# A change to a kernel

A Trainium2 kernel in raw Bass. Each change is traced through the code before it is run; then its result is given, and at the end why.

## The inputs

From the reference program:

~~~python
kernel_name = 'mk_xattn_ffn_d4_seqx_r8_79cab8'
~~~

The reference program's inputs, by name, type and shape:

~~~text
x: float32 [2, 512, 128]
ctx_1024: float32 [2, 77, 128]
mask_Bx1x1xS2_ik0: int32 [2, 1, 1, 77]
mask_1x1xSxS2_fk0: float32 [1, 1, 512, 77]
mask_Bx1xS2_ik1: int32 [2, 1, 77]
L0_xattn_fc_w: float32 [128, 128]
L0_xattn_fc_b: float32 [128]
L0_ffn_W1: float32 [512, 128]
L0_ffn_b1: float32 [512]
L0_ffn_W2: float32 [128, 512]
L0_ffn_b2: float32 [128]
L1_xattn_Wq: float32 [128, 1024]
L1_xattn_bq: float32 [1024]
L1_xattn_Wk: float32 [128, 1024]
L1_xattn_bk: float32 [1024]
L1_xattn_Wv: float32 [128, 1024]
L1_xattn_bv: float32 [1024]
L1_xattn_Wo: float32 [1024, 128]
L1_xattn_bo: float32 [128]
L1_ffn_gate_w: float32 [512, 128]
L1_ffn_up_w: float32 [512, 128]
L1_ffn_down_w: float32 [128, 512]
L1_ffn_s_in: float32 [1]
L1_ffn_s_in_down: float32 [1]
L2_xattn_Wq: float32 [128, 128]
L2_xattn_bq: float32 [128]
L2_xattn_Wk: float32 [128, 128]
L2_xattn_bk: float32 [128]
L2_xattn_Wv: float32 [128, 128]
L2_xattn_bv: float32 [128]
L2_xattn_Wp: float32 [128, 128]
L2_xattn_bp: float32 [128]
L2_ffn_ln1_w: float32 [4, 128]
L2_ffn_ln2_w: float32 [4, 128]
L2_ffn_wq: float32 [4, 128, 1024]
L2_ffn_wk: float32 [4, 128, 256]
L2_ffn_wv: float32 [4, 128, 256]
L2_ffn_wo: float32 [4, 1024, 128]
L2_ffn_wr: float32 [4, 128, 8]
L2_ffn_wg: float32 [4, 8, 128, 256]
L2_ffn_wu: float32 [4, 8, 128, 256]
L2_ffn_wd: float32 [4, 8, 256, 128]
L3_ffn_gate_w: float32 [8, 128]
L3_ffn_w1: float32 [8, 512, 128]
L3_ffn_w2: float32 [8, 128, 512]
L3_ffn_w3: float32 [8, 512, 128]
~~~

## The kernel

This version passes the check below. Parts that the changes do not touch are left out, as marked.

~~~python
from contextlib import ExitStack
import numpy as np
import concourse.bass as bass
from concourse import mybir
F32 = mybir.dt.float32
BF16 = mybir.dt.bfloat16
F32R = mybir.dt.float32r
U32 = mybir.dt.uint32
I32 = mybir.dt.int32
ALU = mybir.AluOpType
ACT = mybir.ActivationFunctionType
AX = mybir.AxisListType
P = 128
NB, S = 2, 512
TPH = S // P
NT = NB * TPH
SC = 77
NH = 16
HK = NH * SC
NCH = -(-HK // P)
LASTCH = HK - (NCH - 1) * P
HPB = 6
L = 4
NG = 4
HD = 64
NE = 8
FF2 = 256
FF3 = 512
FF = 512
EPS = 1e-5
BLOCK = 16
AW = dict(q=0, qs=256, k=512, ks=640, v=768)
AW_COLS = 832
UNITS = NB * 2 * TPH * 2
ALL = NG * UNITS
AHEAD = 4
SLOTS = 5
ITEMS = 13
def transformer_program(nc, a, out):
    with ExitStack() as ctx:
        def sb(name, shape, dt=F32):
            return ctx.enter_context(nc.sbuf_tensor(name, shape, dt))
        def sem(name):
            return ctx.enter_context(nc.semaphore(name))
        psum = ctx.enter_context(nc.psum_tensor("psum", [P, 8, 512], F32))
        scores3 = psum[:, 0:3, :]
        bank = [psum[:, i, :] for i in range(8)]
        first = ExitStack()
        def early(name, shape, dt=F32):
            return first.enter_context(nc.sbuf_tensor(name, shape, dt))
# ... lines 51 to 55 left out
        mask2_f = early("mask2_f", [P, TPH, SC])
        mask2 = early("mask2", [P, TPH, SC])
        xb = early("xb", [P, NT, P])
        v1 = early("v1", [SC, NB, 1024])
        wq_bf = early("wq_bf", [P, 3, 512], BF16)
        first.close()
        x_high, x_low = (sb(f"x_{part}", [P, NT * P], F32R) for part in ("high", "low"))
        aw_high, aw_low = (sb(f"aw_{part}", [P, 768], F32R) for part in ("high", "low"))
        w_high, w_low = (sb(f"w_{part}", [P, 2, 2 * FF3], F32R) for part in ("high", "low"))
        y = sb("y", [P, NT, P])
        ident = sb("ident", [P, P])
        ident_bf = sb("ident_bf", [P, P], BF16)
        causal_bf = sb("causal_bf", [P, P], BF16)
        head_of_feature = sb("head_of_feature", [P, NH])
        half_power = sb("half_power", [P, TPH])
        rope = sb("rope", [P, 4, S])
        expert_id = sb("expert_id", [P, NT, NE])
        expert_id_i = sb("expert_id_i", [P, NT, NE], I32)
        ctxT = sb("ctxT", [P, NB, SC])
        ctxR = sb("ctxR", [SC, NB, P])
        bias_row = sb("bias_row", [P, 4, P])
        fcw = sb("fcw", [P, P])
        b1c = sb("b1c", [P, 4])
        wide = sb("wide", [P, 5, 1024])
        l1wq, l1wk, l1wv, l1bv = wide[:, 0, :], wide[:, 1, :], wide[:, 2, :], wide[:, 4, :]
# ... lines 81 to 96 left out
        xn = sb("xn", [P, NT, P])
# ... lines 98 to 111 left out
        ohead = sb("ohead", [P, 8, S])
        ohalf = sb("ohalf", [P, S])
# ... lines 114 to 130 left out
        xqT_bf, hq_bf, hqT_bf, xq_bf = levels[:, 6:8, :], levels[:, 8:10, :], levels[:, 10:12, :], levels[:, 12, :]
        sgate, hid = ohead[:, 0:2, :], ohead[:, 2:4, :]
        aw = wide[:, 0, 0:AW_COLS]
        wo_sb = wide[:, 1, :].rearrange("p (j n) -> p j n", j=8)
        stream = wide[:, 2:5, :].rearrange("p a n -> p (a n)")
        qT, kT = (qbig[:, 4 * i:4 * i + 4, :].rearrange("p (i j) n -> p i j n", i=2) for i in range(2))
        old_values = valB[:, :, :, :].rearrange("p c b n -> p (c b n)")
        vG = old_values[:, 0:2 * NT * HD].rearrange("p (i t d) -> p i t d", i=2, t=NT)
        acc = old_values[:, 1024:2048].rearrange("p (t d) -> p t d", t=NT)
        rope_c, rope_s = (keyB[:, i, :, :].rearrange("p h k -> p (h k)")[:, 0:2 * S].rearrange("p (i n) -> p i n", i=2)
                          for i in range(2))
        pbuf = ohead[:, 0:SLOTS, :]
        pT = probs[:, :, 0:2 * S].rearrange("p i (e n) -> p i e n", e=2)
        oT2 = big[:, :].rearrange("p (j n) -> p j n", j=8)
        sil = ohead[:, 0:2, :]
        hmo2 = ohead[:, 2:6, :].rearrange("p (h c) n -> p h c n", h=2)
        hmo3 = big[:, 0:4096].rearrange("p (h c n) -> p h c n", h=2, c=4)
        weighted = ohead[:, 6:8, :]
        negmax = sb("negmax", [P, AHEAD])
        psums = sb("psums", [P, SLOTS])
        precs = sb("precs", [P, SLOTS])
        start = sb("start", [P, 10])
        sq_sum = sb("sq_sum", [P, NT])
        logits = sb("logits", [P, NT, NE])
        top = sb("top", [P, NT, NE])
# ... lines 156 to 177 left out
        w_sums, gamma_full, gamma_ready = sem("weight_sums"), sem("gamma_full"), sem("gamma_ready")
        keys_cleared = sem("keys_cleared")
        tr1_full, pT1_ready, av1_full, oT1_ready = (sem(n) for n in ("probs1T_full", "probs1T_ready", "values1_full", "out1_ready"))
        wmax_ready, gmax_ready, wq_ready, wT_full, wT_ready = (sem(n) for n in ("wmax_ready", "gmax_ready", "wq_ready", "wT_full", "wT_ready"))
        xq_ready, xqT_full, xqT_ready = sem("xq_ready"), sem("xqT_full"), sem("xqT_ready")
        gu_full, silu_done, hid_done, hq_ready, hqT_full, hqT_ready = (sem(n) for n in ("gate_up_full", "silu_done", "hid_done", "hq_ready", "hqT_full", "hqT_ready"))
        ld_aw, ld_wo = sem("ld_attn_w"), sem("ld_wo")
        ld_mw = [sem(f"ld_expert_w_slot{k}") for k in range(2)]
        ld_mw3 = [sem(f"ld_expert3_w_slot{k}") for k in range(2)]
        sq_ready, rms_rstd, rms_xn, rms_tp, rms_xT = (sem(n) for n in ("squares_ready", "rms_rstd", "rms_xn", "rms_tp", "rms_xT"))
        y_sum, y_ready = sem("y_sum"), sem("y_ready")
        item_full, item_read, v_ready, rope_out = (sem(n) for n in ("item_full", "item_read", "v_ready", "rope_out"))
        s2_full, max_done, exp2_done, rec2_done, normed = (sem(n) for n in ("s2_full", "max_done", "exp2_done", "rec2_done", "normed"))
        tr2_full, pT2_ready, o2_full, o2_ready, ao_full = (sem(n) for n in ("tr2_full", "pT2_ready", "o2_full", "o2_ready", "attn_out_full"))
        lg_full, top_gap, top_exp, link_r = sem("logits_full"), sem("top_gap"), sem("top_exp"), sem("link_router")
        moe2 = {n: sem(n + "2") for n in ("w_high", "w_low", "up_full", "silu", "h_mul", "down_full", "weighted", "acc_done")}
        moe3 = {n: sem(n + "3") for n in ("w_high", "w_low", "up_full", "silu", "h_mul", "down_full", "weighted", "acc_done")}
        sc3_full, sc3_shift, exp3, pn3, tr3, pT3_ready = (sem(n) for n in ("sc3_full", "sc3_shift", "exp3", "pn3", "tr3_full", "pT3_ready"))
        xh_ready, xl_ready, awh_ready, awl_ready = (sem(n) for n in ("x_high", "x_low", "aw_high", "aw_low"))
        stored = sem("stored")
        class Link:
            def __init__(self, eng, s, base=0):
                self.eng, self.s, self.base, self.n = eng, s, base, 0
            def __call__(self, ins):
                ins.then_inc(self.s, 1)
                self.n += 1
                self.eng.wait_ge(self.s, self.base + self.n)
        def tile_probs(u):
            if u % 3 < 2:
                return probs[:, u % 3, :]
            spare = rope[:, :, :] if u // NT == 1 else qbig[:, 2:4, :]
            return spare.rearrange("p a n -> p (a n)")[:, 0:HK]
        def half(t, h):
            return t[:, TPH * h:TPH * (h + 1), :]
        def tok(n):
            return slice(n * P, (n + 1) * P)
        def three_banks(n_banks):
            if n_banks == 2:
                return scores3[:, 0:2, 0:HPB * SC].rearrange("p b (h k) -> p b h k", k=SC)
            return scores3[:, 2, 0:4 * SC].rearrange("p (h k) -> p h k", k=SC)
        QUERY_TILES = (3, 1, 2, 0)
        def unit(u):
            j = u % UNITS
            return u // UNITS, j // 16, (j // 8) % 2, QUERY_TILES[(j // 2) % TPH], j % 2
        def keys_of(u):
            return P * (unit(u)[3] + 1)
        def item_after(u):
            g, j = divmod(u, UNITS)
            for i in range(ITEMS):
                if g + 1 < NG and j == 5 + i * 20 // (ITEMS - 1):
                    return g + 1, i
            return None
        block = ctx.enter_context(nc.Block())
        @block.sync
        def _(sp):
            sp.dma_start(x[:, :, :], a["x"].rearrange("b (t p) d -> p (b t) d", p=P)).then_inc(ld_x, 16)
            sp.dma_start(ctxT[:, :, :], a["ctxT"]).then_inc(ld_c, 16)
            sp.dma_start(ctxR[:, :, :], a["ctxR"]).then_inc(ld_c, 16)
            sp.dma_start(mask0_i[:, :, :], a["mask0"].partition_broadcast(P)).then_inc(ld_0, 16)
# ... lines 237 to 273 left out
                    sp.wait_ge(moe3["down_full"], ex * 2 + 1)
                    sp.dma_start(stream[:, k * 1536:(k + 1) * 1536], a["expert3_w"][ex]).then_inc(ld_mw3[k], 16)
            sp.wait_ge(x_updated, 16)
            sp.dma_start(out.rearrange("b (t p) d -> p (b t) d", p=P), x[:, :, :]).then_inc(stored, 16)
            sp.wait_ge(stored, 16)
        @block.gpsimd
        def _(pool):
            link = Link(pool, link_p)
            link(pool.memset(ident[:, :], 0.0))
            link(pool.affine_select(out=ident[:, :], in_=ident[:, :], compare_op=ALU.not_equal, fill=1.0,
                                    base=0, pattern=[[-1, P]], channel_multiplier=1))
            pool.tensor_copy(ident_bf[:, :], ident[:, :])
            pool.tensor_copy(spread[:, :, :], ident[0:SC, 0:SC].unsqueeze(1).broadcast_to([SC, NH, SC]))
            link(pool.memset(head_of_feature[:, :], 1.0))
            link(pool.affine_select(out=head_of_feature[:, :], in_=head_of_feature[:, :], compare_op=ALU.is_ge,
                                    fill=0.0, base=0, pattern=[[-8, NH]], channel_multiplier=1))
            link(pool.affine_select(out=head_of_feature[:, :], in_=head_of_feature[:, :], compare_op=ALU.is_ge,
                                    fill=0.0, base=7, pattern=[[8, NH]], channel_multiplier=-1))
            link(pool.memset(head_of_pair[:, :, :], 1.0))
            link(pool.affine_select(out=head_of_pair[:, :, :], in_=head_of_pair[:, :, :], compare_op=ALU.is_ge,
                                    fill=0.0, base=0, pattern=[[P, NCH], [-SC, NH]], channel_multiplier=1))
            link(pool.affine_select(out=head_of_pair[:, :, :], in_=head_of_pair[:, :, :], compare_op=ALU.is_ge,
                                    fill=0.0, base=SC - 1, pattern=[[-P, NCH], [SC, NH]], channel_multiplier=-1))
            pool.memset(ones[:, :], 1.0)
            link(pool.memset(causal_bf[:, :], 0.0))
# ... lines 299 to 308 left out
            def rsqrt(k, h, link):
                pool.wait_ge(ln_stats, k)
                cols = slice(TPH * h, TPH * (h + 1))
                link(pool.tensor_scalar(var_eps[:, cols], mean_var[:, cols, 1], EPS, None, ALU.add))
                pool.tensor_tensor(rstd[:, cols], var_eps[:, cols], half_power[:, :], ALU.pow).then_inc(ln_rstd, 1)
            def add_bias(k, n, h):
                if k >= 2:
                    pool.wait_ge(x_updated, k - 1)
                else:
                    pool.wait_ge(ld_x, 16)
                pool.tensor_tensor(half(xb, h), half(x, h),
                                   bias_row[:, n, :].unsqueeze(1).broadcast_to([P, TPH, P]),
                                   ALU.add).then_inc(biased, 1)
            def norm_probs(u):
                pool.wait_ge(rec_done, u + 1)
                pr = tile_probs(u).rearrange("p (h k) -> p h k", k=SC)
                pool.tensor_tensor(pr, pr, rowrec[:, u % 3, :].unsqueeze(2).broadcast_to([P, NH, SC]),
                                   ALU.mult).then_inc(pn_done, 1)
# ... lines 327 to 329 left out
            def attend(block, row, u0):
                for h in range(NB):
                    add_bias(2 * block + h if block < 4 else 8 + h, row, h)
                for u in range(NT):
                    norm_probs(u0 + u)
                    if u == TPH + 1:
                        rsqrt(2 * block + 3, 0, link)
                rsqrt(2 * block + 4, 1, link)
# ... lines 338 to 350 left out
            def rms_rsqrt(n, h):
                pool.wait_ge(sq_ready, n + 1)
                cols = slice(TPH * h, TPH * (h + 1))
                pool.tensor_tensor(rstd[:, cols], var_eps[:, cols], half_power[:, :], ALU.pow).then_inc(rms_rstd, 1)
            def gather_experts(m, base):
                for k in range(2):
                    for h in range(NB):
                        pool.wait_ge(m["weighted"], (base + k) * 2 + h + 1)
                        pool.tensor_tensor(half(acc, h), half(acc, h),
                                           weighted[:, h, :].rearrange("p (t d) -> p t d", t=TPH), ALU.add)\
                            .then_inc(m["acc_done"], 1)
            with pool.Fori(0, L) as l:
                for h in range(NB):
                    rms_rsqrt(l * 4 + h, h)
                for u in range(ALL):
                    n = keys_of(u)
                    pool.wait_ge(rec2_done, l * ALL + u + 1)
                    pool.tensor_tensor(pbuf[:, u % SLOTS, 0:n], pbuf[:, u % SLOTS, 0:n],
                                       precs[:, u % SLOTS:u % SLOTS + 1].broadcast_to([P, n]), ALU.mult)\
                        .then_inc(normed, 1)
                for h in range(NB):
                    rms_rsqrt(l * 4 + 2 + h, h)
                with pool.Fori(0, NE // 2) as ee:
                    gather_experts(moe2, l * NE + ee * 2)
            for h in range(NB):
                rsqrt(13 + h, h, link)
            for h in range(NB):
                rsqrt(15 + h, h, link)
            with pool.Fori(0, NE // 2) as ee:
                gather_experts(moe3, ee * 2)
        @block.tensor
        def _(pe):
            def to_features(k, h):
                pe.wait_ge(xn_ready, k if k <= 6 else k + 2 if k <= 8 else k + 4)
                if k >= 2:
                    pe.wait_ge(xnT_ready, k - 1)
                for t in range(TPH):
                    mm = pe.transpose(bank[7][:, tok(t)], xn[:, TPH * h + t, :], ident[:, :])
                mm.then_inc(tp_full, 1)
            def spread_values(src, n):
                flat = spread[:, :, :].rearrange("k h j -> k (h j)")
                for c in range(NCH):
                    rows = P if c < NCH - 1 else LASTCH
                    o = bank[3 + c % 4][0:rows, 0:NB * P]
                    if n + c >= 4:
                        pe.wait_ge(prep_free, n + c - 3)
                    pe.matmul(o, flat[:, c * P:c * P + rows], src[:, :, :].rearrange("k b d -> k (b d)"),
                              start=True, stop=True).then_inc(prep_full, 1)
            def score_tile(u, lhs):
                if u >= 1:
                    pe.wait_ge(s_free, u)
                for n, (h0, nh) in enumerate(((0, HPB), (HPB, HPB), (2 * HPB, NH - 2 * HPB))):
                    mm = pe.matmul(bank[n][:, 0:nh * SC], lhs[0],
                                   lhs[1][:, h0:h0 + nh, :].rearrange("p h k -> p (h k)"), start=True, stop=True)
                mm.then_inc(s_full, 1)
            def turn_probs(u, n):
                pe.wait_ge(pn_done, u + 1)
                if n >= 1:
                    pe.wait_ge(pT_ready, n)
                for c in range(NCH):
                    rows = P if c < NCH - 1 else LASTCH
                    mm = pe.transpose(bank[3 + c // 4][0:rows, tok(c % 4)], tile_probs(u)[:, c * P:c * P + rows],
                                      ident[:, :])
                mm.then_inc(tr_full, 1)
            def attend(u0, n0, k, w, first_half):
                def scored(u):
                    if u % TPH == 0:
                        first_half(u // TPH)
                    score_tile(u0 + u, (qsrc[:, tok(u)], keyB[:, u // TPH, :, :]))
# ... lines 420 to 443 left out
            pe.wait_ge(w_sums, 1)
            pe.matmul(bank[7][:, 0:2], ones[:, :], wsum[:, :], start=True, stop=True).then_inc(gamma_full, 1)
            pe.wait_ge(gamma_ready, 1)
            qsrc = xnT
# ... lines 448 to 452 left out
            for h in range(NB):
# ... lines 454 to 458 left out
                for c in range(4):
                    if h == 1:
                        pe.wait_ge(h_ready, c + 1)
                    pe.matmul(bank[c], w1T[:, tok(c)], xnT[:, h * S:(h + 1) * S],
                              start=True, stop=True).then_inc(h_full, 1)
            for h in range(NB):
                for c in range(4):
# ... lines 466 to 473 left out
            for n in range(12):
# ... lines 475 to 478 left out
                if n < 8:
                    pe.matmul(bank[n % 4][:, 0:NB * SC], l1wk[:, tok(n)], ctxT[:, :, :].rearrange("p b k -> p (b k)"),
                              start=True, stop=True).then_inc(prep_full, 1)
                else:
                    b, m = divmod(n - 8, 2)
                    pe.matmul(bank[n % 4][0:SC, :], ctxT[:, b, :], l1wv[:, m * 512:(m + 1) * 512],
                              start=True, stop=True).then_inc(prep_full, 1)
            def queries(h, j, b, first_free):
                first_free()
                pe.matmul(bank[b], l1wq[:, tok(j)], xnT[:, h * S:(h + 1) * S],
                          start=True, stop=True).then_inc(q_full, 1)
            for h in range(NB):
                to_features(5 + h, h)
            pe.wait_ge(prep_free, P1 + 12)
            pe.wait_ge(xnT_ready, 5)
            for j in range(8):
                queries(0, j, 3 + j % 4, lambda: pe.wait_ge(q_ready, j - 3) if j >= 4 else pe.wait_ge(x_updated, 4))
            def scored(n):
                h, t = divmod(n, TPH)
# ... lines 498 to 510 left out
            for n in range(NT):
# ... lines 512 to 515 left out
                for r in range(4):
                    R = 4 * n + r
# ... lines 518 to 554 left out
            def turn_input(h):
                pe.wait_ge(xq_ready, h + 1)
                if h == 0:
                    pe.wait_ge(x_updated, 6)
                else:
                    pe.wait_ge(xqT_ready, h)
                for t in range(TPH):
                    mm = pe.transpose(bank[7].bitcast(BF16)[:, tok(t)], xq_bf[:, tok(t)], ident_bf[:, :])
                mm.then_inc(xqT_full, 1)
            def gate_up(n):
                h, t = divmod(n, TPH)
                if t == 0:
                    pe.wait_ge(xqT_ready, h + 1)
                if n >= 2:
                    pe.wait_ge(hid_done, n // 2)
                pe.matmul(bank[n % 2], xqT_bf[:, h, tok(t)], wT_bf[:, 0, :], start=True, stop=True)
                pe.matmul(bank[2 + n % 2], xqT_bf[:, h, tok(t)], wT_bf[:, 1, :],
                          start=True, stop=True).then_inc(gu_full, 1)
            def down(n):
                h, t = divmod(n, TPH)
# ... lines 575 to 600 left out
            pe.matmul(bank[0][:, 0:NB * SC], l2w[:, 1, :], ctxT[:, :, :].rearrange("p b k -> p (b k)"),
                      start=True, stop=True).then_inc(prep_full, 1)
            for b in range(NB):
                mm = pe.matmul(bank[1][0:SC, tok(b)], ctxT[:, b, :], l2w[:, 2, :], start=True, stop=True)
# ... lines 605 to 611 left out
            for h in range(NB):
                pe.wait_ge(xnT_ready, 7 + h)
                pe.matmul(bank[h], l2w[:, 0, :], xnT[:, h * S:(h + 1) * S],
                          start=True, stop=True).then_inc(q_full, 1)
            pe.wait_ge(prep_free, P2 + 2 + NCH)
            pe.wait_ge(q_ready, 18)
            attend(2 * NT, NT, 8, l2w[:, 3, :], lambda h: None)
            def rms_features(n, h):
                pe.wait_ge(rms_xn, n + 1)
                if h == 1:
                    pe.wait_ge(rms_xT, n)
                for t in range(TPH):
                    mm = pe.transpose(bank[7][:, tok(t)], xn[:, TPH * h + t, :], ident[:, :])
                mm.then_inc(rms_tp, 1)
            def route(w, b):
                for n in range(NT):
                    mm = pe.matmul(bank[b][:, n * NE:(n + 1) * NE], xnT[:, tok(n)], w, start=True, stop=True)
                mm.then_inc(lg_full, 1)
            def experts(m, ld, base, nc_, cols, hbuf):
                F = nc_ * P
# ... lines 632 to 653 left out
            def three_passes(to, w, h):
                high, low = (t[:, h * S:(h + 1) * S] for t in (x_high, x_low))
                pe.matmul(to, w[0], high, start=True, stop=False)
                pe.matmul(to, w[1], high, start=False, stop=False)
                return pe.matmul(to, w[0], low, start=False, stop=True)
            def project(n, i, b, n_banks):
# ... lines 660 to 669 left out
                else:
                    st, swapped = divmod(i - 1, 2)
                    h = st % 2
                    o = AW["ks" if swapped else "k"] if st < 2 else AW["qs" if swapped else "q"] + (st - 2) // 2 * P
                    if i == 1:
                        pe.wait_ge(awl_ready, n + 1)
# ... lines 676 to 678 left out
            with pe.Fori(0, L) as l:
# ... lines 680 to 686 left out
                def scores(u):
                    g, b, p, qt, e = unit(u)
                    n = P * (qt + 1)
                    if u % UNITS == 0:
                        pe.wait_ge(v_ready, l * NG + g + 1)
                        pe.wait_ge(rope_out, (l * NG + g) * 6 + 6)
                    if u >= AHEAD:
                        pe.wait_ge(exp2_done, l * ALL + u - AHEAD + 1)
                    pe.matmul(bank[u % AHEAD][:, 0:n], qT[:, g % 2, p, b * S + qt * P:b * S + (qt + 1) * P],
                              kT[:, g % 2, e, b * S:b * S + n], start=True, stop=False)
                    pe.matmul(bank[u % AHEAD][:, n - P:n], ident_bf[:, :], causal_bf[:, :],
                              start=False, stop=True).then_inc(s2_full, 1)
                def turn(u):
                    g, b, p, qt, e = unit(u)
                    pe.wait_ge(normed, l * ALL + u + 1)
                    if u >= 2:
                        pe.wait_ge(pT2_ready, l * ALL + u - 1)
                    for kb in range(qt + 1):
                        mm = pe.transpose(bank[4 + e][:, tok(kb)], pbuf[:, u % SLOTS, tok(kb)], ident[:, :])
                    mm.then_inc(tr2_full, 1)
                def values(m):
                    g, b, p, qt, _ = unit(2 * m)
                    pe.wait_ge(pT2_ready, l * ALL + 2 * m + 2)
                    if m % TPH == 0 and m > 0:
                        pe.wait_ge(o2_ready, l * (NG * 4) + m // TPH)
                    for kb in range(qt + 1):
                        for e in range(2):
                            mm = pe.matmul(bank[6][64 * e:64 * e + 64, tok(qt)], vG[:, g % 2, TPH * b + kb, :],
                                           pT[:, m % 2, e, tok(kb)], start=(kb == 0), stop=(kb == qt))
                    if m % TPH == TPH - 1:
                        mm.then_inc(o2_full, 1)
                for u in range(AHEAD):
                    scores(u)
                for u in range(ALL):
                    if u + AHEAD < ALL:
                        scores(u + AHEAD)
                    if item_after(u):
                        g, i = item_after(u)
                        project(l * NG + g, i, 7, 1)
                    turn(u)
                    if u % 2 == 1 and u >= 3:
                        values(u // 2 - 1)
                values(ALL // 2 - 1)
                pe.wait_ge(ld_wo, l * 16 + 16)
                pe.wait_ge(exp2_done, (l + 1) * ALL)
                pe.wait_ge(o2_ready, (l + 1) * (NG * 4))
                for h in range(NB):
# ... lines 734 to 769 left out
        def _(act):
            def features_out(k, h):
                act.wait_ge(tp_full, k)
                nc.scalar.copy(xnT[:, h * S:(h + 1) * S], bank[7]).then_inc(xnT_ready, 1)
            def exp_tile(u, scale):
                act.wait_ge(sub_done, u + 1)
                act.wait_ge(s_free, u + 1)
                nc.scalar.activation(tile_probs(u), tile_probs(u), ACT.Exp, scale=scale).then_inc(exp_done, 1)
            def probsT_out(u):
                act.wait_ge(tr_full, u + 1)
                t = u % TPH
                for n, (c0, nch) in enumerate(((0, 4), (4, 4), (8, 1))):
                    nc.scalar.copy(probsT[:, c0:c0 + nch, tok(t)],
                                   bank[3 + n][:, 0:nch * P].rearrange("p (c n) -> p c n", c=nch))
                nc.scalar.copy(probsT[0:LASTCH, NCH - 1, tok(t)], bank[5][0:LASTCH, P:2 * P]).then_inc(pT_ready, 1)
            def attend(u0, n0, scale):
                exp_tile(u0, scale)
                for u in range(NT):
                    if u + 1 < NT:
                        exp_tile(u0 + u + 1, scale)
                    probsT_out(n0 + u)
                    if u % TPH == TPH - 1:
                        act.wait_ge(av_full, (n0 + u + 1) // TPH)
                        nc.scalar.copy(ohalf[:, :], bank[6]).then_inc(oT_ready, 1)
            features_out(1, 0)
            features_out(2, 1)
# ... lines 796 to 806 left out
            def query_out(h, j, b):
                act.wait_ge(q_full, 8 * h + j + 1)
                nc.scalar.activation(qbig[:, j, h * S:(h + 1) * S], bank[b], ACT.Identity,
                                     bias=l1bqk[:, 0, j:j + 1]).then_inc(q_ready, 1)
            for j in range(8):
                query_out(0, j, 3 + j % 4)
            def scored(n):
                exp_tile(NT + n, 0.125)
                if n < TPH:
                    for j in (2 * n, 2 * n + 1):
                        query_out(1, j, 6 + j % 2)
            scored(0)
            for n in range(NT):
                if n + 1 < NT:
                    scored(n + 1)
                for r in range(4):
                    R = 4 * n + r
# ... lines 824 to 826 left out
                if n % TPH == TPH - 1:
                    for j in range(8):
                        act.wait_ge(av1_full, 8 * (n // TPH) + j + 1)
                        nc.scalar.copy(ohead[:, j, :], bank[5 + j % 2]).then_inc(oT1_ready, 1)
            for m in range(3):
                act.wait_ge(wT_full, m + 1)
                nc.scalar.copy(wT_bf[:, m, :], bank[m].bitcast(BF16)[:, 0:512]).then_inc(wT_ready, 1)
            def input_out(h):
                act.wait_ge(xqT_full, h + 1)
                nc.scalar.copy(xqT_bf[:, h, :], bank[7].bitcast(BF16)[:, 0:512]).then_inc(xqT_ready, 1)
# ... lines 837 to 858 left out
            def rms_out(l, which, h):
                n = l * 4 + 2 * which + h
                act.wait_ge(rms_tp, n + 1)
                nc.scalar.activation(xnT[:, h * S:(h + 1) * S], bank[7], ACT.Copy,
                                     scale=ln_now[:, which:which + 1]).then_inc(rms_xT, 1)
                act.wait_ge(rms_xT, n + 1)
                nc.scalar.copy(x_high[:, h * S:(h + 1) * S], xnT[:, h * S:(h + 1) * S]).then_inc(xh_ready, 1)
            def attn_weights_high(n):
                act.wait_ge(ld_aw, n * 16 + 16)
                nc.scalar.copy(aw_high[:, :], aw[:, 0:768]).then_inc(awh_ready, 1)
            def weights_high(m, ld, base, ex, nc_, cols):
                k, F = ex % 2, nc_ * P
                act.wait_ge(ld[k], base * 8 + (ex // 2 + 1) * 16)
                nc.scalar.copy(w_high[:, k, 0:2 * F], stream[:, k * cols:k * cols + 2 * F]).then_inc(m["w_high"], 1)
            def experts(m, ld, base, nc_, cols):
                for ex in range(NE):
                    for i in range(2 * nc_):
                        n = (base + ex) * (2 * nc_) + i
                        act.wait_ge(m["up_full"], n + 1)
                        if i >= 2:
                            act.wait_ge(m["h_mul"], n - 1)
                        nc.scalar.activation(sil[:, i % 2, :], bank[i % 2], ACT.Silu).then_inc(m["silu"], 1)
                    if ex + 1 < NE:
                        weights_high(m, ld, base, ex + 1, nc_, cols)
            def values_in(n, parity, b):
                act.wait_ge(item_full, n * ITEMS + 2)
                nc.scalar.copy(vG[:, parity].rearrange("p t d -> p (t d)"), bank[b]).then_inc(v_ready, 1)
            act.wait_ge(ld_3, 80)
            with act.Fori(0, L) as l:
# ... lines 888 to 891 left out
                def exp_unit(u):
                    n = keys_of(u)
                    act.wait_ge(max_done, l * ALL + u + 1)
                    nc.scalar.activation(pbuf[:, u % SLOTS, 0:n], bank[u % AHEAD][:, 0:n], ACT.Exp,
                                         bias=negmax[:, u % AHEAD:u % AHEAD + 1],
                                         accum_out=psums[:, u % SLOTS:u % SLOTS + 1]).then_inc(exp2_done, 1)
                def out_ready(i):
                    act.wait_ge(o2_full, l * (NG * 4) + i + 1)
                    b = (i // 2) % 2
                    nc.scalar.copy(oT2[:, (i // 4) * 2 + i % 2, b * S:(b + 1) * S], bank[6]).then_inc(o2_ready, 1)
                for u in range(AHEAD):
                    exp_unit(u)
                for u in range(ALL):
                    if u + AHEAD < ALL:
                        exp_unit(u + AHEAD)
                    n = keys_of(u)
                    act.wait_ge(tr2_full, l * ALL + u + 1)
                    nc.scalar.copy(pT[:, (u // 2) % 2, u % 2, 0:n], bank[4 + u % 2][:, 0:n]).then_inc(pT2_ready, 1)
                    if item_after(u) and item_after(u)[1] == 0:
# ... lines 911 to 940 left out
        def _(dve):
            link = Link(dve, link_d)
            def norm_half(k, h, src, dst=xn):
                for t in range(TPH):
                    ins = nc.vector.bn_stats(stats[:, TPH * h + t, :], src[:, TPH * h + t, :])
# ... lines 946 to 956 left out
            def place_values(n):
                for c in range(NCH):
                    rows = P if c < NCH - 1 else LASTCH
                    dve.wait_ge(prep_full, n + c + 1)
                    nc.vector.tensor_tensor(
                        valB[0:rows, c, :, :].rearrange("p b (h d) -> p b h d", h=NH),
                        bank[3 + c % 4][0:rows, 0:NB * P].rearrange("p (b h d) -> p b h d", b=NB, h=NH),
                        head_of_pair[0:rows, c, :].unsqueeze(1).unsqueeze(3).broadcast_to([rows, NB, NH, P // NH]),
                        ALU.mult).then_inc(prep_free, 1)
            def place_keys(src):
                for b in range(NB):
                    ins = nc.vector.tensor_tensor(keyB[:, b, :, :],
                                                  src[:, b, :].unsqueeze(1).broadcast_to([P, NH, SC]),
                                                  head_of_feature[:, :].unsqueeze(2).broadcast_to([P, NH, SC]),
                                                  ALU.mult)
                return ins
            def shift(u, mask):
# ... lines 974 to 986 left out
                nc.vector.tensor_tensor(pr, pr, rowmax[:, u % 3, :].unsqueeze(2).broadcast_to([P, NH, SC]),
                                        ALU.subtract).then_inc(sub_done, 1)
            def shift_unmasked(u):
                dve.wait_ge(s_full, u + 1)
# ... lines 991 to 998 left out
                nc.vector.tensor_tensor(pr2, three_banks(2), m2.unsqueeze(3).broadcast_to([P, 2, HPB, SC]),
                                        ALU.subtract).then_inc(sub_done, 1)
                nc.vector.tensor_tensor(pr[:, 2 * HPB:NH, :], three_banks(1),
                                        m[:, 2 * HPB:NH].unsqueeze(2).broadcast_to([P, NH - 2 * HPB, SC]),
                                        ALU.subtract).then_inc(s_free, 1)
            def nv_scales(src, nb, g, o, link):
                am, s8, magic, rq = (nvb[:, i, o:o + nb] for i in (0, 1, 2, 3))
                link(nc.vector.tensor_reduce(am, src, AX.X, ALU.max, apply_absolute_value=True))
                link(nc.vector.tensor_scalar(am, am, 1.0 / 6.0, gscale[:, g:g + 1], ALU.mult, ALU.mult))
                link(nc.vector.tensor_scalar(am, am, 448.0, None, ALU.min))
                link(nc.vector.tensor_scalar(magic.bitcast(U32), am.bitcast(U32), 0x7F800000, None, ALU.bitwise_and))
                link(nc.vector.tensor_scalar(magic, magic, 2.0 ** -6, 1.5 * 2.0 ** 20, ALU.max, ALU.mult))
                link(nc.vector.tensor_tensor(s8, am, magic, ALU.add))
                link(nc.vector.tensor_tensor(s8, s8, magic, ALU.subtract))
                link(nc.vector.tensor_scalar(rq, s8, grec[:, g:g + 1], 1e-30, ALU.mult, ALU.max))
                link(nc.vector.reciprocal(rq, rq))
                link(nc.vector.tensor_scalar(rq, rq, 1.0 + 2.0 ** -22, None, ALU.mult))
            def nv_elements(dst, src, nb, nvt, link):
                v, m, t = (nvt[:, i, 0:nb * BLOCK].rearrange("p (n b) -> p n b", b=BLOCK) for i in range(3))
                s8, rq = (nvb[:, i, 0:nb].unsqueeze(2).broadcast_to([P, nb, BLOCK]) for i in (1, 3))
                link(nc.vector.tensor_tensor(v, src, rq, ALU.mult))
                link(nc.vector.tensor_scalar(v, v, 6.0, -6.0, ALU.min, ALU.max))
                link(nc.vector.tensor_scalar(m.bitcast(U32), v.bitcast(U32), 0x7F800000, None, ALU.bitwise_and))
                link(nc.vector.tensor_scalar(m, m, 1.0, 1.5 * 2.0 ** 22, ALU.max, ALU.mult))
                link(nc.vector.tensor_tensor(t, v, m, ALU.add))
                link(nc.vector.tensor_tensor(t, t, m, ALU.subtract))
                return nc.vector.tensor_tensor(dst, t, s8, ALU.mult)
            def sums(u):
                dve.wait_ge(exp_done, u + 1)
                link(nc.vector.tensor_reduce(rowsum[:, u % 3, :],
                                             tile_probs(u).rearrange("p (h k) -> p h k", k=SC), AX.X, ALU.add))
                nc.vector.reciprocal(rowrec[:, u % 3, :], rowsum[:, u % 3, :]).then_inc(rec_done, 1)
            def add_out(k, h, b, src):
                dve.wait_ge(y_full, k + 1 if k < 10 else k - 1)
                nc.vector.tensor_tensor(half(x, h), bank[b].rearrange("p (t d) -> p t d", t=TPH), half(src, h),
                                        ALU.add).then_inc(x_updated, 1)
                dve.wait_ge(x_updated, k + 1)
            def attend(block, scored, bank_out, next_dst):
                u0 = NT * (block // 2)
                def finish(h):
                    dve.wait_ge(biased, 2 * block + h + 1 if block < 4 else 7 + h)
                    add_out(2 * block + h, h, bank_out, xb)
                    norm_half(2 * block + 3 + h, h, x, next_dst)
# ... lines 1042 to 1060 left out
            nc.vector.tensor_reduce(wsum[:, 1:2], w2T[:, :, :], AX.XY, ALU.add,
                                    apply_absolute_value=True).then_inc(w_sums, 1)
            dve.wait_ge(gamma_full, 1)
            nc.vector.tensor_scalar(wrec[:, :], bank[7][:, 0:2], 1.0 / (FF * P), EPS, ALU.mult,
# ... lines 1065 to 1067 left out
            ROUND = 1.5 * 2.0 ** 23
# ... lines 1069 to 1113 left out
            def quantise_input(h):
                src = half(xn, h).rearrange("p t (n b) -> p (t n) b", b=BLOCK)
                if h == 1:
                    dve.wait_ge(xqT_full, 1)
                nv_scales(src, 32, 3, 0, link)
                nv_elements(xq_bf[:, :].rearrange("p (n b) -> p n b", b=BLOCK), src, 32, nvt_values, link)\
                    .then_inc(xq_ready, 1)
# ... lines 1121 to 1135 left out
            def add_scaled(k, h):
                dve.wait_ge(y_full, k + 1)
                nc.vector.scalar_tensor_tensor(
                    half(x, h).rearrange("p t d -> p (t d)"), bank[5 + h], alpha[:, 2:3],
                    half(x, h).rearrange("p t d -> p (t d)"), ALU.mult, ALU.add).then_inc(x_updated, 1)
                dve.wait_ge(x_updated, k + 1)
# ... lines 1142 to 1171 left out
            def add_clipped(n, h, src):
                nc.vector.tensor_tensor(half(y, h), half(y, h), src, ALU.add).then_inc(y_sum, 1)
                dve.wait_ge(y_sum, n + 1)
                nc.vector.tensor_scalar(half(y, h), half(y, h), 100.0, -100.0, ALU.min, ALU.max).then_inc(y_ready, 1)
                dve.wait_ge(y_ready, n + 1)
            def one_hot(i, k):
                return nc.vector.tensor_tensor(hot[:, i, :, :], expert_id[:, :, :],
                                               top_f[:, :, k:k + 1].broadcast_to([P, NT, NE]), ALU.is_equal)
# ... lines 1180 to 1192 left out
            def blend(w1, w2, link):
                link(nc.vector.tensor_tensor(hot[:, 2, :, :], hot[:, 2, :, :], w1.unsqueeze(2).broadcast_to([P, NT, NE]), ALU.mult))
                link(nc.vector.tensor_tensor(hot[:, 3, :, :], hot[:, 3, :, :], w2.unsqueeze(2).broadcast_to([P, NT, NE]), ALU.mult))
                return nc.vector.tensor_tensor(comb[:, :, :].rearrange("p e t -> p t e"), hot[:, 2, :, :],
                                               hot[:, 3, :, :], ALU.add)
            def tokens_low(n, h):
                part = slice(h * S, (h + 1) * S)
                dve.wait_ge(xh_ready, n + 1)
                nc.vector.tensor_tensor(x_low[:, part], xnT[:, part], x_high[:, part].bitcast(F32),
                                        ALU.subtract).then_inc(xl_ready, 1)
            def attn_weights_low(n):
                dve.wait_ge(awh_ready, n + 1)
                nc.vector.tensor_tensor(aw_low[:, :], aw[:, 0:768], aw_high[:, :].bitcast(F32), ALU.subtract).then_inc(awl_ready, 1)
            def weights_low(m, base, ex, nc_, cols):
                k, F = ex % 2, nc_ * P
                dve.wait_ge(m["w_high"], base + ex + 1)
                nc.vector.tensor_tensor(w_low[:, k, 0:2 * F], stream[:, k * cols:k * cols + 2 * F],
                                        w_high[:, k, 0:2 * F].bitcast(F32), ALU.subtract).then_inc(m["w_low"], 1)
            def experts(m, base, nc_, cols, hbuf):
                for ex in range(NE):
# ... lines 1213 to 1228 left out
            def rope_product(n, parity, i, b):
                st, swapped = divmod(i - 1, 2)
                dve.wait_ge(item_full, n * ITEMS + i + 2)
                if st >= 2:
                    dve.wait_ge(rope_out, n * 6 + st - 1)
                nc.vector.tensor_tensor((rope_s if swapped else rope_c)[:, st % 2, :], bank[b],
                                        rope[:, (2 if st < 2 else 0) + swapped, :], ALU.mult).then_inc(item_read, 1)
                if not swapped:
                    return
                dve.wait_ge(item_read, n * (ITEMS - 1) + i)
                for e in range(2 if st < 2 else 1):
                    if st < 2:
                        rows, to = slice(64 * e, 64 * e + 64), kT[:, parity, e, st * S:(st + 1) * S]
                    else:
                        rows, to = slice(0, P), qT[:, parity, st // 2 - 1, (st % 2) * S:(st % 2 + 1) * S]
                    ins = nc.vector.tensor_tensor(to[rows], rope_c[rows, st % 2, :], rope_s[rows, st % 2, :], ALU.add)
                ins.then_inc(rope_out, 1)
            ROUTER_LINKS = 10
# ... lines 1247 to 1250 left out
            with dve.Fori(0, L) as l:
# ... lines 1252 to 1255 left out
                for h in range(NB):
                    tokens_low(l * 4 + h, h)
                for i in range(1, ITEMS):
                    rope_product(l * NG, 0, i, i % 4)
                def row_max(u):
                    dve.wait_ge(s2_full, l * ALL + u + 1)
                    nc.vector.tensor_reduce(negmax[:, u % AHEAD:u % AHEAD + 1], bank[u % AHEAD][:, 0:keys_of(u)],
                                            AX.X, ALU.max, negate=True).then_inc(max_done, 1)
                def row_rec(u):
                    dve.wait_ge(exp2_done, l * ALL + u + 1)
                    nc.vector.reciprocal(precs[:, u % SLOTS:u % SLOTS + 1],
                                         psums[:, u % SLOTS:u % SLOTS + 1]).then_inc(rec2_done, 1)
                for u in range(AHEAD):
                    row_max(u)
                for u in range(3):
                    row_rec(u)
                for u in range(ALL):
                    if u + AHEAD < ALL:
                        row_max(u + AHEAD)
                    if u + 3 < ALL:
                        row_rec(u + 3)
                    if item_after(u) and item_after(u)[1] > 0:
                        g, i = item_after(u)
                        rope_product(l * NG + g, g % 2, i, 7)
                    if u % UNITS == 3 and u + UNITS < ALL:
                        attn_weights_low(l * NG + u // UNITS + 1)
                for h in range(NB):
                    dve.wait_ge(ao_full, l * 2 + h + 1)
                    add_clipped(l * 4 + h, h, bank[h].rearrange("p (t d) -> p t d", t=TPH))
                    rms_half(l * 4 + 2 + h, h)
                weights_low(moe2, l * NE, 0, 2, 768)
                for h in range(NB):
                    tokens_low(l * 4 + 2 + h, h)
                rlink = Link(dve, link_r, l * ROUTER_LINKS)
# ... lines 1290 to 1310 left out
            DROP = 0.1 / (P * 256)
            for h in range(NB):
# ... lines 1313 to 1319 left out
                nc.vector.tensor_tensor(pr, pr, rowmax[:, h, 0:TPH].unsqueeze(2).broadcast_to([P, TPH, SC]),
                                        ALU.subtract).then_inc(sc3_shift, 1)
            for h in range(NB):
                dve.wait_ge(exp3, h + 1)
# ... lines 1324 to 1350 left out
            link(nc.vector.tensor_tensor(g1, keep[:, 1, :, :], hot[:, 2, :, :], ALU.mult))
            nc.vector.tensor_tensor(keep[:, 1, :, :], keep[:, 1, :, :], g1, ALU.subtract).then_inc(top_gap, 1)
            dve.wait_ge(top_gap, L + 1)
            dve.wait_ge(top_exp, L + 1)
# ... lines 1355 to 1364 left out
def host_layout(v):
# ... lines 1366 to 1390 left out
    ang = np.tile(np.arange(S, dtype=np.float32)[None, :] * inv[:, None], (4, 1))
# ... lines 1392 to 1397 left out
    def swapped(w):
        w = w.reshape(*w.shape[:-1], -1, 2, HD // 2)
        return w[..., ::-1, :].reshape(*w.shape[:-3], -1)
# ... lines 1401 to 1410 left out
def kernel(**inputs):
    import concourse.bacc as bacc
    from concourse.bass_utils import run_bass_kernel_spmd
    nc = bacc.Bacc("TRN2", target_bir_lowering=False, num_devices=1)
    arrays = host_layout(inputs)
    aps = {k: nc.dram_tensor(f"in_{k}", t.shape, mybir.dt.from_np(t.dtype), kind="ExternalInput").ap()
           for k, t in arrays.items()}
    out = nc.dram_tensor("out", (NB, S, P), F32, kind="ExternalOutput").ap()
    transformer_program(nc, aps, out)
    r = run_bass_kernel_spmd(nc, [{f"in_{k}": t for k, t in arrays.items()}], core_ids=[0])
    return r.results[0]["out"]
~~~

## The check

Each version is built for the chip and then run in the instruction-level simulator with its race detector on. The run must end, and the outputs must be finite and agree with the reference within bounds. A version can fail by a data race, a semaphore race, a deadlock, NaN or inf, wrong values, a read of memory that it has not written, or a refusal by the build. The simulator fills memory that was never written with NaN and refuses most reads of bytes that still belong to an earlier tile.

## Change 1, to the kernel above

~~~diff
--- before.py
+++ after.py
@@ -215,7 +215,7 @@
             if n_banks == 2:
                 return scores3[:, 0:2, 0:HPB * SC].rearrange("p b (h k) -> p b h k", k=SC)
             return scores3[:, 2, 0:4 * SC].rearrange("p (h k) -> p h k", k=SC)
-        QUERY_TILES = (3, 1, 2, 0)
+        QUERY_TILES = (0, 3, 1, 2)
         def unit(u):
             j = u % UNITS
             return u // UNITS, j // 16, (j // 8) % 2, QUERY_TILES[(j // 2) % TPH], j % 2
~~~

### Trace

1. The diff has one hunk: the tuple `QUERY_TILES` goes from (3, 1, 2, 0) to (0, 3, 1, 2).
   - `unit(u)[3]` and `keys_of(u)` change, and with them the column extents in banks 0-3, banks 4-5, bank 6, `pbuf`, `pT`, `qT` and `kT`.
   - No semaphore count, slot index or loop bound changes.

2. Is it still a permutation?
   - `QUERY_TILES[(j // 2) % TPH]` with TPH = 4 gives, for j = 0..7, qt 0,0,3,3,1,1,2,2, with widths n = 128,128,512,512,256,256,384,384.
   - j = 8 starts again at qt 0 with p = 1; j = 31 is qt 2, b = 1, p = 1, e = 1.
   - Every (b, p, qt, e) appears once per group, and all engines call the same `unit`, so they agree.

3. Score banks: u = 2 and 3 now write all 512 columns of banks 2 and 3, where they wrote 256. Can that hit unread projection results?
   - Before u = 0, `pe.wait_ge(v_ready, l * NG + g + 1)` and `pe.wait_ge(rope_out, (l * NG + g) * 6 + 6)` cover the ACT read of the values and the DVE reads `rope_product(l * NG, 0, i, i % 4)`. The whole of each bank is free.
   - Later, scores(u) waits `exp2_done` for u-4. That exp waited `max_done`, so both readers of the bank are finished. For u = 64 the wait is l*128 + 61, whatever the width.

4. Accumulation in the score bank. At qt = 0, the first matmul covers 0:128 with `start=True`, and the causal one covers `n - P:n` = 0:128 with `start=False`. At qt = 3 the second covers 384:512. Its columns are always inside the first's, so their bits are set and the mask is added. The Trainium skill (PSUM) states this flag behaviour.

5. `pbuf` has slots u % 5, and slots 2 and 3 start with 512 columns.
   - Is a former tenant of `ohead`, such as `hmo2` in `ohead[:, 2:6, :]`, still being read? Exp(2) follows `max_done`, then `s2_full` from a PE matmul behind the previous iteration's PE reads. The Trainium skill (TensorE) says matmuls complete in program order, so those reads are over.
   - Reuse: exp_unit(u+4) takes slot (u-1) % 5, after ACT waited `tr2_full` for u-1. That transpose followed `normed`, which followed `rec2_done`. The old slot, `psums` and `precs` have all been consumed.
   - The last exp, u = 127, is issued at loop u = 123, after the wait for u = 122; both use slot 2. The wait closes it.

6. `negmax` slot u % 4: row_max(u+4) waits `s2_full` u+5, whose scores waited exp(u). The bias has been read.

7. `pT` widens in one place: odd m now carries qt 3 and 2, so `pT[:, 1, e, :]` reaches 512 columns per e instead of 256.
   - The view is `probs[:, :, 0:2 * S]`, 1024 of HK = 1232 columns, so e = 1 ends at 1024, within bounds.
   - Overwrite of pair m-2: values(m-2) is issued at u = 2m-1, before turn(2m), and ACT copies after `tr2_full` of turn(2m). For m = 3, values(1) is issued at u = 5 and turn(6) after it. Ordered by PE completion order.
   - Unwritten columns: turn writes tok(kb) for kb 0..qt, ACT copies 0:n, and values reads kb 0..qt. Exactly equal, even when a narrow tile precedes a wide one.
   - Other aliases of `probs` may stand in left-out lines; no printed loop line uses those columns for anything else.

8. Banks 4 and 5: turn(u) waits `pT2_ready` l*128 + u - 1, so unit u-2 has been copied. Units 0 and 1 write 128 columns where they wrote 512, a subset. Units 2 and 3 come later under the wait.

9. Bank 6: values(0) writes tok(0), values(1) tok(3), values(2) tok(1), values(3) tok(2), then `o2_full`.
   - `start=True` clears the bank's bits in its quadrants, but the other query tiles' sums are complete; e = 0 and 1 use different quadrants.
   - values(4) waits `o2_ready` before writing. `oT2` index i is m // 4, independent of tile order.

10. Group hand-over: item 0 of g+1 comes at j = 5; the last values of g-1 is issued at j = 1 of g. `kT` and `qT` of that parity had their last scores still earlier. `item_after` uses only g and j. Parts of `project` are left out, but its calls and arguments are unchanged.

11. Deadlock: each wait target uses u, m or l, never qt, and the instruction sequence per unit still increments once. Only transpose and value-matmul counts inside a unit vary. No new cycle arises.

12. No printed line fails. The riskiest new access is the wider odd `pT` half, closed by `act.wait_ge(tr2_full, l * ALL + u + 1)` behind values(m-2). The forecast is a pass, with a small reserve for left-out aliases.

Verdict before the run: it passes the check (chance of passing: 95 in 100).

### Result

The version passed the check.

## Why change 1 passed

A near version deadlocked:

~~~text
DeadlockException: Deadlock detected!
simulate(): machine quiescent with 25 timeline(s) still parked — deadlock:
  core 0 I-10281: parked on SemWait { wait: SyncWait { sync_type: semaphore, id: 172, ant_name: Some("item_full"), wait_mode: sem_ge_reg, wait_value: None, wait_reg: Some("SP_tmp_100") }, receive_overhead_ns: 0 }
  core 0 I-2130: parked on SemWait { wait: SyncWait { sync_type: semaphore, id: 181, ant_name: Some("low_done"), wait_mode: sem_ge_reg, wait_value: None, wait_reg: Some("PE_tmp_2127") }, receive_overhead_ns: 29 }
[cut]
~~~

From that version to this one (the hunks that bear on the fault; 6 others are left out):

~~~diff
--- before.py
+++ after.py
@@ -221,5 +216,5 @@
                 return scores3[:, 0:2, 0:HPB * SC].rearrange("p b (h k) -> p b h k", k=SC)
             return scores3[:, 2, 0:4 * SC].rearrange("p (h k) -> p h k", k=SC)
-        QUERY_TILES = (3, 1, 2, 0)
+        QUERY_TILES = (0, 3, 1, 2)
         def unit(u):
             j = u % UNITS
@@ -227,8 +222,4 @@
         def keys_of(u):
             return P * (unit(u)[3] + 1)
-        def split(u):
-            return unit(u)[4] == 0 and unit(u)[3] >= 2
-        def splits(u):
-            return sum(split(v) for v in range(u + 1))
         def item_after(u):
             g, j = divmod(u, UNITS)
@@ -709,16 +699,9 @@
                 def turn(u):
                     g, b, p, qt, e = unit(u)
-                    if split(u):
-                        pe.wait_ge(low_done, l * splits(ALL - 1) + splits(u))
-                    else:
-                        pe.wait_ge(normed, l * ALL + u + 1)
+                    pe.wait_ge(normed, l * ALL + u + 1)
                     if u >= 2:
                         pe.wait_ge(pT2_ready, l * ALL + u - 1)
                     for kb in range(qt + 1):
-                        if split(u):
-                            pe.matmul(bank[4 + e][:, tok(kb)], p_high[:, u % SLOTS, tok(kb)], ident_h[:, :], start=True, stop=False)
-                            mm = pe.matmul(bank[4 + e][:, tok(kb)], p_low[u % SLOTS][:, tok(kb)], ident_h[:, :], start=False, stop=True)
-                        else:
-                            mm = pe.transpose(bank[4 + e][:, tok(kb)], pbuf[:, u % SLOTS, tok(kb)], ident[:, :])
+                        mm = pe.transpose(bank[4 + e][:, tok(kb)], pbuf[:, u % SLOTS, tok(kb)], ident[:, :])
                     mm.then_inc(tr2_full, 1)
                 def values(m):
@@ -1283,10 +1266,4 @@
                     nc.vector.reciprocal(precs[:, u % SLOTS:u % SLOTS + 1],
                                          psums[:, u % SLOTS:u % SLOTS + 1]).then_inc(rec2_done, 1)
-                def low_part(u):
-                    n = keys_of(u)
-                    dve.wait_ge(normed, l * ALL + u + 1)
-                    nc.vector.scalar_tensor_tensor(p_low[u % SLOTS][:, 0:n], pbuf[:, u % SLOTS, 0:n],
-                                                   precs[:, u % SLOTS:u % SLOTS + 1], p_high[:, u % SLOTS, 0:n],
-                                                   ALU.mult, ALU.subtract).then_inc(low_done, 1)
                 for u in range(AHEAD):
                     row_max(u)
@@ -1298,6 +1275,4 @@
                     if u + 3 < ALL:
                         row_rec(u + 3)
-                    if u + 2 < ALL and split(u + 2):
-                        low_part(u + 2)
                     if item_after(u) and item_after(u)[1] > 0:
                         g, i = item_after(u)
~~~

The order of query tiles could most easily break a hand-off sized for one particular unit. In this version none is: `turn` waits `pe.wait_ge(normed, l * ALL + u + 1)`, and the Pool loop adds one `normed` for every u in `range(ALL)`, whatever the tile. The wider odd `pT` half is kept right by the copy behind `act.wait_ge(tr2_full, l * ALL + u + 1)`. That transpose is issued after `values(m - 2)`, and the Trainium skill (TensorE) says matmuls finish in program order.

The near version lacked that uniformity. With (3, 1, 2, 0), units 0 and 4 satisfy `split`, and `turn(0)` waits `low_done` for 1. Its only producer is called as `low_part(u + 2)` from u = 0, so `low_part(0)` never runs. `low_part(4)` comes at u = 2, but DVE stops at u = 1: `row_max(5)` needs `scores(5)`, which PE issues after `turn(0)`. The message shows a PE wait parked on "low_done"; that it is `turn(0)` follows from the code, since the message names no unit. The `item_full` wait is likely a consequence. The rule, from the code: every awaited unit needs its producer issued ahead of that wait's dependents. With (0, 3, 1, 2), the first split unit would be 2, reached at u = 0 (that combination: not run).

On a chip. No chip run of this version is shown, and a pass in the simulator leaves that open.

The trace in hindsight. The forecast was right. Step 11 decided it, with steps 7 and 8 behind it: wait targets do not depend on the tile, and the wide `pT` half is ordered. Step 1 is too broad in saying that no loop bound changes: `for kb in range(qt + 1)` in `turn` and `values` does vary by unit, as step 11 allows, and nothing later rests on it. Recounted: UNITS 32, ALL 128, the wait at u = 64 is l*128 + 61, 127 and 122 share slot 2, and the last `values` of a group falls at j = 1 of the next. Steps 7 and 10 leaned partly on left-out lines, namely other uses of `probs` and parts of `project`; the pass settles those doubts for the simulator only. The trace named no second fault.

To carry over. When a change reorders units in a software-pipelined loop, list the first units by number and check that each wait's producer is issued for them, including units before a look-ahead call such as `u + 2` begins. Then recheck the width of every slot that a wider unit now lands in.
